# Rescheduling of the product, degree and layer-norm stages across batches, with a retained copy of x

A Trainium2 kernel in raw Bass, reviewed for correctness before it was run.

## The reference

~~~python
import numpy as np
import jax
import jax.numpy as jnp
def _softmax(x, axis=-1):
    return jax.nn.softmax(x, axis=axis)
def _gelu(x):
    return jax.nn.gelu(x, approximate=True)
def _silu(x):
    return jax.nn.silu(x)
def _sigmoid(x):
    return jax.nn.sigmoid(x)
def _layernorm(x, axis=-1, eps=1e-05):
    m = jnp.mean(x, axis=axis, keepdims=True)
    v = jnp.var(x, axis=axis, keepdims=True)
    return (x - m) / jnp.sqrt(v + eps)
def _scatter_add(tgt, idx, src, axis=0):
    return tgt.at[idx].add(src)
def _segment_sum(src, seg, n):
    return jax.ops.segment_sum(src, seg, n)
kernel_name = 'mk_adj_resnorm_d1_adj_r2_8ff179'
def setup_inputs(seed: int=0):
    np.random.seed(seed)
    _w = jnp.asarray
    def _rec_inputs():
        import jax
        import jax.numpy as jnp
        _gk = jax.random.key(seed)
        x = -0.000929 + 1 * jax.random.normal(jax.random.fold_in(_gk, 1), (8, 2048, 64), jnp.float32)
        _w = (1.0 + jnp.arange(2048, dtype=jnp.float32)) ** (-0.5)
        _w = _w / _w.mean()
        _pij = jnp.clip(0.00390625 * _w[:, None] * _w[None, :], 0.0, 1.0)
        _a = jax.random.uniform(jax.random.fold_in(_gk, 2), (8, 2048, 2048)) < _pij
        _a = jnp.logical_or(_a, jnp.eye(2048, dtype=bool))
        _af = _a.astype(jnp.float32)
        _af = _af * jax.random.uniform(jax.random.fold_in(_gk, 3), (8, 2048, 2048), jnp.float32, 0.05, 1)
        adj = _af
        return (x, adj)
    x, adj = _rec_inputs()
    def _L0_gnn_setup():
        import jax, jax.numpy as jnp
        import numpy as np
        B, N, C, R = (4, 2048, 64, 16)
        EPS = 1e-12
        key = jax.random.key(seed)
        k_x, k_w, k_u = jax.random.split(key, 3)
        x = jax.random.normal(k_x, (B, N, C), dtype=jnp.float32)
        W = jax.random.uniform(k_w, (B, N, N), dtype=jnp.float32)
        U = 0.01 * jax.random.normal(k_u, (N, R), dtype=jnp.float32)
        w_scale = jnp.asarray(1.0, dtype=jnp.float32)
        return {'x': x, 'W': W, 'U': U, 'w_scale': w_scale}
    _L0_gnn_all = _L0_gnn_setup()
    _L0_gnn_in = {k: v for k, v in _L0_gnn_all.items() if k in ('U', 'w_scale')}
    del _L0_gnn_all
    return {'x': x, 'adj': adj, 'L0_gnn_U': _L0_gnn_in['U'], 'L0_gnn_w_scale': _L0_gnn_in['w_scale']}
def reference(x, adj, L0_gnn_U, L0_gnn_w_scale):
    import jax
    import jax.numpy as jnp
    def _L0_gnn_ref(x, W, U, w_scale):
        import jax, jax.numpy as jnp
        import numpy as np
        B, N, C, R = (4, 2048, 64, 16)
        EPS = 1e-12
        Ws = 0.5 * (W + jnp.swapaxes(W, -1, -2))
        A = jax.nn.sigmoid(U @ U.T)
        K = Ws * A[None, :, :]
        deg = jnp.maximum(K.sum(axis=-1), EPS)
        d = jax.lax.rsqrt(deg)
        K = K * d[:, :, None] * d[:, None, :]
        return w_scale * jnp.einsum('bnm,bmc->bnc', K, x)
    x = _layernorm(x + _L0_gnn_ref(x, adj, L0_gnn_U, L0_gnn_w_scale), axis=-1)
    return x
_drawn_inputs = setup_inputs
def setup_inputs(seed=0):
    import zlib
    import numpy as np
    out = dict(_drawn_inputs(seed))
    spreads = {}
    factors = {'L0_gnn_U': 64.0}
    for name, (base, spread) in spreads.items():
        noise = np.random.default_rng([zlib.crc32(name.encode()), seed]).standard_normal(out[name].shape)
        drawn = base * np.exp(spread * noise) if base else spread * noise
        out[name] = jnp.asarray(drawn.astype(out[name].dtype))
    for name, factor in factors.items():
        out[name] = (out[name] * factor).astype(out[name].dtype)
    return out
~~~

## The kernel before

This version passed the check below.

~~~python
from contextlib import ExitStack
import numpy as np
import concourse.bass as bass
from concourse import mybir
ALU = mybir.AluOpType
ACT = mybir.ActivationFunctionType
F32 = mybir.dt.float32
F32R = mybir.dt.float32r
AX_X = mybir.AxisListType.X
P = 128
G = 4
UW = G * P
DEG_EPS = 1e-12
LN_EPS = 1e-5
STEPS = [(1, 0), (1, 1), (0, 0), (2, 0), (3, 1), (3, 0), (2, 1), (3, 2), (2, 2), (3, 3)]
HALF0_STEP = 6
LOADS = [u for i, j in STEPS for u in (((i, j), (j, i)) if i != j else ((i, j),))]
PAIRS = [((1, 0), (0, 1)), ((0, 0), (1, 1)), ((0, 2), (0, 3)), ((1, 2), (1, 3)),
         ((2, 0), (3, 1)), ((3, 0), (2, 1)), ((3, 2), (2, 3)), ((2, 2), (3, 3))]
PAIR_OF = {u: q for q, pair in enumerate(PAIRS) for u in pair}
def lower_width(step, r):
    i, j = STEPS[step]
    return UW if i != j else P * (r + 1)
def upper_rows(step):
    return G if STEPS[step][0] != STEPS[step][1] else G - 1
LOWER = [(s, r) for s in range(len(STEPS)) for r in range(G)]
UPPER = [(s, r) for s in range(len(STEPS)) for r in range(upper_rows(s))]
NL, NU, NQ = len(LOWER), len(UPPER), len(PAIRS)
UPPERS_TO = [sum(upper_rows(t) for t in range(s + 1)) for s in range(len(STEPS))]
A_AT = [sum(lower_width(*g) for g in LOWER[:n]) for n in range(NL + 1)]
CARRIED = range(4, NQ)
CARRIED_PARTS = [4, 4, 3, 3, 2]
OWN_PARTS = {8: 4, 9: 4, 10: 8}
YT_STEP = 5
Y_COPY_STEP = 4
def kernel_body(nc, x, adj, u, w_scale, out):
    B, N, C = x.shape
    R = u.shape[1]
    NC = N // P
    NU_SIDE = N // UW
    assert N == NU_SIDE * UW and 2 * C == P and 4 * R <= P and NU_SIDE == 4
    with ExitStack() as ctx:
        def sb(name, shape, dt=F32, scope=ctx):
            return scope.enter_context(nc.sbuf_tensor(name, shape, dt))
        def sem(name):
            return ctx.enter_context(nc.semaphore(name))
        with ExitStack() as early:
            ut_a = sb("ut_a", [P, N], F32R, early)
            ut_b = sb("ut_b", [P, N], F32R, early)
            stack_a = sb("stack_a", [P, NC, P], F32, early)
            stack_b = sb("stack_b", [P, NC, P], F32, early)
        place = [(2, 2), (3, 3), (3, 2), (2, 3)]
        place += [n for n in LOADS if n not in place]
        K = {n: sb(f"k_{n[0]}{n[1]}", [P, G, UW]) for n in place}
        A = sb("gate", [P, A_AT[NL]])
        xt = sb("xt", [P, NC, C])
        z = sb("z", [P, NC, C])
        h = sb("h", [P, NC, C])
        y_sb = sb("y_sb", [P, 2, UW])
        ident = sb("ident", [P, P])
        deg_parts = sb("deg_parts", [P, NC, 5])
        deg = sb("deg", [P, NC])
        d = sb("d", [P, NC])
        f = sb("f", [P, NC])
        minus_half = sb("minus_half", [P, NC])
        mean = sb("mean", [P, NC])
        var = sb("var", [P, NC])
        rstd = sb("rstd", [P, NC])
        ws = sb("ws", [P, 1])
        u_sb = h[:, :, :].rearrange("p n c -> p (n c)")[:, 0:NC * R].rearrange("p (n r) -> p n r", n=NC)
        tw = ctx.enter_context(nc.psum_tensor("tw", [P, 2, UW], F32))
        kt = ctx.enter_context(nc.psum_tensor("kt", [P, 2, UW], F32))
        yp = ctx.enter_context(nc.psum_tensor("yp", [P, 2, UW], F32))
        yt = ctx.enter_context(nc.psum_tensor("yt", [P, 2, UW], F32))
        loaded = {n: sem(f"loaded_{n[0]}{n[1]}") for n in LOADS}
        u_loaded, ws_loaded, x_loaded, out_stored = sem("u_loaded"), sem("ws_loaded"), sem("x_loaded"), sem("out_stored")
        const_ready, ident_ready = sem("const_ready"), sem("ident_ready")
        high_ready, stack_ready = sem("high_ready"), sem("stack_ready")
        ut_done, ut_copied = sem("ut_done"), sem("ut_copied")
        uu_done, gate_ready = sem("uu_done"), sem("gate_ready")
        tw_done, sum_done, lower_done = sem("tw_done"), sem("sum_done"), sem("lower_done")
        kt_done, upper_done = sem("kt_done"), sem("upper_done")
        deg_summed, deg_ready, d_ready, z_ready = sem("deg_summed"), sem("deg_ready"), sem("d_ready"), sem("z_ready")
        prod_done, y_copied, yt_done = sem("prod_done"), sem("y_copied"), sem("yt_done")
        f_ready, y_scaled, h_ready = sem("f_ready"), sem("y_scaled"), sem("h_ready")
        h_summed, mean_ready, centered, squared = sem("h_summed"), sem("mean_ready"), sem("centered"), sem("squared")
        sq_summed, var_ready, rstd_ready, normed = sem("sq_summed"), sem("var_ready"), sem("rstd_ready"), sem("normed")
        first_unit = {m: min(q for q, pair in enumerate(PAIRS) for n in pair if n[1] == m) for m in range(NU_SIDE)}
        last_unit = {m: max(q for q, pair in enumerate(PAIRS) for n in pair if n[1] == m) for m in range(NU_SIDE)}
        def rows_of(t, b):
            return t[b, :, :].rearrange("(n p) c -> p n c", p=P)
        def per_row(v, n0, n1):
            return v[:, n0:n1].unsqueeze(2).broadcast_to([P, n1 - n0, C])
        block = ctx.enter_context(nc.Block())
        @block.sync
        def _(sp):
            def load_unit(b, n):
                i, j = n
                src = adj[b, i * UW:(i + 1) * UW, j * UW:(j + 1) * UW].rearrange("(g p) m -> p g m", p=P)
                sp.dma_start(K[n][:, :, :], src).then_inc(loaded[n], 16)
            sp.dma_start(u_sb, u.rearrange("(n p) r -> p n r", p=P)).then_inc(u_loaded, 16)
            for n in LOADS:
                if n in ((3, 2), (2, 3)):
                    sp.wait_ge(ut_done, 8)
                if n in ((2, 2), (3, 3)):
                    sp.wait_ge(uu_done, NL)
                load_unit(0, n)
            with sp.Fori(1, B) as b:
                passed = -1
                for n in LOADS:
                    if PAIR_OF[n] > passed:
                        passed = PAIR_OF[n]
                        sp.wait_ge(prod_done, b * NQ + (passed + 1 - NQ))
                    load_unit(b, n)
                sp.wait_ge(normed, b)
                sp.dma_start(rows_of(out, b - 1), h[:, :, :]).then_inc(out_stored, 16)
            sp.wait_ge(normed, B)
            sp.dma_start(rows_of(out, B - 1), h[:, :, :]).then_inc(out_stored, 16)
            sp.wait_ge(out_stored, 16 * B)
        @block.gpsimd
        def _(pool):
            nc.gpsimd.memset(ident[:, :], 0.0).then_inc(const_ready, 1)
            pool.wait_ge(const_ready, 1)
            nc.gpsimd.affine_select(out=ident[:, :], in_=ident[:, :], compare_op=ALU.not_equal, fill=1.0,
                                    base=0, pattern=[[-1, P]], channel_multiplier=1).then_inc(ident_ready, 1)
            nc.gpsimd.memset(minus_half[:, :], -0.5).then_inc(const_ready, 1)
            pool.wait_ge(const_ready, 2)
            def norm(b):
                pool.wait_ge(y_scaled, 2 * b + 2)
                nc.gpsimd.tensor_tensor(h[:, :, :], h[:, :, :], xt[:, :, :], ALU.add).then_inc(h_ready, 1)
                pool.wait_ge(mean_ready, b + 1)
                nc.gpsimd.tensor_tensor(h[:, :, :], h[:, :, :], per_row(mean, 0, NC),
                                        ALU.add).then_inc(centered, 1)
                pool.wait_ge(var_ready, b + 1)
                nc.gpsimd.tensor_tensor(rstd[:, :], var[:, :], minus_half[:, :], ALU.pow).then_inc(rstd_ready, 1)
                pool.wait_ge(rstd_ready, b + 1)
                nc.gpsimd.tensor_tensor(h[:, :, :], h[:, :, :], per_row(rstd, 0, NC),
                                        ALU.mult).then_inc(normed, 1)
            def degrees(b, half):
                pool.wait_ge(deg_ready, 2 * b + half + 1)
                s = slice(8 * half, 8 * half + 8)
                nc.gpsimd.tensor_tensor(d[:, s], deg[:, s], minus_half[:, s], ALU.pow).then_inc(d_ready, 1)
            degrees(0, 0)
            degrees(0, 1)
            with pool.Fori(1, B) as b:
                norm(b - 1)
                degrees(b, 0)
                degrees(b, 1)
            norm(B - 1)
        @block.tensor
        def _(pe):
            def transpose_adjacency(b, s, r, first):
                i, j = STEPS[s]
                g = s * G + r
                if r == 0:
                    pe.wait_ge(loaded[(j, i)], b * 16 + 16)
                if not (first and g < 2):
                    pe.wait_ge(sum_done, b * NL + (g - 1))
                for c in range(lower_width(s, r) // P):
                    t = pe.transpose(tw[:, g % 2, c * P:(c + 1) * P], K[(j, i)][:, c, r * P:(r + 1) * P],
                                     ident[:, :])
                t.then_inc(tw_done, 1)
            def transpose_rows(b, s, r, first):
                i, j = STEPS[s]
                g = UPPER.index((s, r))
                if r == 0:
                    pe.wait_ge(lower_done, b * NL + G * (s + 1))
                if not (first and g < 2):
                    pe.wait_ge(upper_done, b * NU + (g - 1))
                chunks = range(G) if i != j else range(r + 1, G)
                for k, c in enumerate(chunks):
                    t = pe.transpose(kt[:, g % 2, k * P:(k + 1) * P], K[(i, j)][:, c, r * P:(r + 1) * P],
                                     ident[:, :])
                t.then_inc(kt_done, 1)
            def product(b, q, c, first=False):
                if c == 0:
                    half = max(n[0] for n in PAIRS[q]) // 2
                    if q in (0, 4):
                        pe.wait_ge(z_ready, 2 * b + half + 1)
                    if q == 0 and not first:
                        pe.wait_ge(y_copied, 2 * b)
                for n, m in PAIRS[q]:
                    at = (m % 2) * C
                    t = pe.matmul(yp[at:at + C, m // 2, :], z[:, n * G + c, :], K[(n, m)][:, c, :],
                                  start=(q == first_unit[m] and c == 0), stop=(q == last_unit[m] and c == G - 1))
                if c == G - 1:
                    t.then_inc(prod_done, 1)
            def transpose_y(b, first):
                for k in range(2):
                    pe.wait_ge(y_copied, 2 * b + (k + 1))
                    if k == 0 and not first:
                        pe.wait_ge(y_scaled, 2 * b)
                    for c in range(G):
                        t = pe.transpose(yt[:, k, c * P:(c + 1) * P], y_sb[:, k, c * P:(c + 1) * P], ident[:, :])
                    t.then_inc(yt_done, 1)
            def outer_product(g):
                s, r = LOWER[g]
                i, j = STEPS[s]
                if g >= 2:
                    pe.wait_ge(gate_ready, g - 1)
                w = lower_width(s, r)
                pe.matmul(yt[:, g % 2, 0:w], ut_a[:, (i * G + r) * P:(i * G + r + 1) * P],
                          ut_b[:, j * UW:j * UW + w], start=True, stop=True).then_inc(uu_done, 1)
            def steps(b, first):
                carried = [(q, c) for q in CARRIED for c in range(G)]
                own = [(q, c) for q in range(NQ) if q not in CARRIED for c in range(G)]
                for s in range(len(STEPS) + 1):
                    parts = []
                    if s < len(CARRIED_PARTS) and not first:
                        parts = [(b - 1, *p) for p in carried[:CARRIED_PARTS[s]]]
                        carried = carried[CARRIED_PARTS[s]:]
                    elif s in OWN_PARTS:
                        parts = [(b, *p) for p in own[:OWN_PARTS[s]]]
                        own = own[OWN_PARTS[s]:]
                    if first and s < 8:
                        for g in range(5 * s, 5 * s + 5):
                            outer_product(g)
                    if s == YT_STEP and not first:
                        transpose_y(b - 1, False)
                    ups = upper_rows(s - 1) if s else 0
                    for r in range(G + 1):
                        if r < G and s < len(STEPS):
                            transpose_adjacency(b, s, r, first)
                        for part in parts[r * len(parts) // G:(r + 1) * len(parts) // G]:
                            product(*part, first=first)
                        if s and 1 <= r <= ups:
                            transpose_rows(b, s - 1, r - 1, first)
            pe.wait_ge(ident_ready, 1)
            for k, (src, dst) in enumerate([(stack_a, yp), (stack_a, yt), (stack_b, tw), (stack_b, kt)]):
                if k % 2 == 0:
                    pe.wait_ge(stack_ready, k // 2 + 1)
                for n in range(8):
                    t = pe.transpose(dst[:, n // G, (n % G) * P:(n % G + 1) * P], src[:, 8 * (k % 2) + n, :],
                                     ident[:, :])
                    if n % G == G - 1:
                        t.then_inc(ut_done, 1)
            pe.wait_ge(ut_copied, 8)
            steps(0, True)
            with pe.Fori(1, B) as b:
                steps(b, False)
            for q in CARRIED:
                for c in range(G):
                    product(B - 1, q, c)
            transpose_y(B - 1, False)
        @block.scalar
        def _(act):
            def gate_row(g):
                w = lower_width(*LOWER[g])
                act.wait_ge(uu_done, g + 1)
                nc.scalar.activation(A[:, A_AT[g]:A_AT[g] + w], yt[:, g % 2, 0:w],
                                     ACT.Sigmoid).then_inc(gate_ready, 1)
            def upper_row(b, s, r):
                i, j = STEPS[s]
                g = UPPER.index((s, r))
                c0, part = (0, i) if i != j else (P * (r + 1), 4)
                n = j * G + r
                act.wait_ge(kt_done, b * NU + (g + 1))
                nc.scalar.activation(K[(j, i)][:, r, c0:UW], kt[:, g % 2, 0:UW - c0], ACT.Copy,
                                     accum_out=deg_parts[:, n, part:part + 1]).then_inc(upper_done, 1)
            def copy_y(b):
                act.wait_ge(prod_done, b * NQ + NQ)
                for k in range(2):
                    nc.scalar.activation(y_sb[:, k, :], yp[:, k, :], ACT.Copy).then_inc(y_copied, 1)
            def square(b):
                act.wait_ge(centered, b + 1)
                nc.scalar.activation(y_sb[:, :, :].rearrange("p k w -> p (k w)"),
                                     h[:, :, :].rearrange("p n c -> p (n c)"), ACT.Square).then_inc(squared, 1)
            def load_x(b):
                act.dma_start(xt[:, :, :], rows_of(x, b)).then_inc(x_loaded, 16)
            def steps(b, first):
                for s in range(len(STEPS) + 1):
                    if first and s < 8:
                        for g in range(5 * s, 5 * s + 5):
                            gate_row(g)
                    for r in range(upper_rows(s - 1) if s else 0):
                        upper_row(b, s - 1, r)
                    if first:
                        continue
                    if s == Y_COPY_STEP:
                        act.wait_ge(sq_summed, b - 1) if False else None
                        copy_y(b - 1)
                    if s == 6:
                        act.wait_ge(h_ready, b)
                        load_x(b)
                    if s == 7:
                        square(b - 1)
            act.dma_start(ws[:, :], w_scale.partition_broadcast(P)).then_inc(ws_loaded, 16)
            load_x(0)
            act.wait_ge(ut_done, 8)
            for k in range(4):
                src = (tw, kt)[k // 2]
                nc.scalar.activation(ut_b[:, k * UW:(k + 1) * UW], src[:, k % 2, :], ACT.Copy).then_inc(ut_copied, 1)
            steps(0, True)
            with act.Fori(1, B) as b:
                steps(b, False)
            copy_y(B - 1)
            square(B - 1)
        @block.vector
        def _(dve):
            def add_row(b, g):
                s, r = LOWER[g]
                w = lower_width(s, r)
                row = K[STEPS[s]][:, r, 0:w]
                if r == 0:
                    dve.wait_ge(loaded[STEPS[s]], b * 16 + 16)
                dve.wait_ge(tw_done, b * NL + (g + 1))
                nc.vector.tensor_tensor(row, tw[:, g % 2, 0:w], row, ALU.add).then_inc(sum_done, 1)
            def gate_product(b, g, first):
                s, r = LOWER[g]
                i, j = STEPS[s]
                w = lower_width(s, r)
                row = K[(i, j)][:, r, 0:w]
                if first:
                    dve.wait_ge(gate_ready, g + 1)
                dve.wait_ge(sum_done, b * NL + (g + 1))
                nc.vector.tensor_tensor_reduce(row, row, A[:, A_AT[g]:A_AT[g] + w], 1.0, 0.0, ALU.mult, ALU.add,
                                               deg_parts[:, i * G + r, j:j + 1]).then_inc(lower_done, 1)
            def make_z(b, half, first):
                n0, n1 = 8 * half, 8 * half + 8
                top = len(STEPS) - 1 if half else HALF0_STEP
                dve.wait_ge(lower_done, b * NL + G * (top + 1))
                dve.wait_ge(upper_done, b * NU + UPPERS_TO[top])
                nc.vector.tensor_reduce(deg[:, n0:n1], deg_parts[:, n0:n1, :], AX_X, ALU.add).then_inc(deg_summed, 1)
                dve.wait_ge(deg_summed, 2 * b + (half + 1))
                nc.vector.tensor_scalar(deg[:, n0:n1], deg[:, n0:n1], 0.5, DEG_EPS, ALU.mult,
                                        ALU.max).then_inc(deg_ready, 1)
                dve.wait_ge(d_ready, 2 * b + (half + 1))
                dve.wait_ge(x_loaded, b * 16 + 16)
                if not first:
                    dve.wait_ge(prod_done, b * NQ)
                nc.vector.tensor_tensor(z[:, n0:n1, :], xt[:, n0:n1, :], per_row(d, n0, n1),
                                        ALU.mult).then_inc(z_ready, 1)
            def scale_y(b, first):
                nc.vector.tensor_scalar(f[:, :], d[:, :], ws[:, 0:1], 0.5, ALU.mult, ALU.mult).then_inc(f_ready, 1)
                dve.wait_ge(f_ready, b + 1)
                if not first:
                    dve.wait_ge(out_stored, b * 16)
                for k in range(2):
                    dve.wait_ge(yt_done, 2 * b + (k + 1))
                    src = yt[:, k, :].rearrange("p (c half e) -> p half c e", c=G, half=2)
                    fk = f[:, 8 * k:8 * k + 8].rearrange("p (half c) -> p half c", half=2).unsqueeze(3)
                    dst = h[:, 8 * k:8 * k + 8, :].rearrange("p (half c) e -> p half c e", half=2)
                    nc.vector.tensor_tensor(dst, src, fk.broadcast_to([P, 2, G, C]),
                                            ALU.mult).then_inc(y_scaled, 1)
            def row_mean(b):
                dve.wait_ge(h_ready, b + 1)
                nc.vector.tensor_reduce(mean[:, :], h[:, :, :], AX_X, ALU.add).then_inc(h_summed, 1)
                dve.wait_ge(h_summed, b + 1)
                nc.vector.tensor_scalar(mean[:, :], mean[:, :], -1.0 / C, None, ALU.mult).then_inc(mean_ready, 1)
            def row_var(b):
                dve.wait_ge(squared, b + 1)
                nc.vector.tensor_reduce(var[:, :], y_sb[:, :, :].rearrange("p k (n c) -> p (k n) c", c=C), AX_X,
                                        ALU.add).then_inc(sq_summed, 1)
                dve.wait_ge(sq_summed, b + 1)
                nc.vector.tensor_scalar(var[:, :], var[:, :], 1.0 / C, LN_EPS, ALU.mult,
                                        ALU.add).then_inc(var_ready, 1)
            def steps(b, first):
                for g in range(NL + 1):
                    if g < NL:
                        add_row(b, g)
                    if g:
                        gate_product(b, g - 1, first)
                    if g == G * 6 and not first:
                        scale_y(b - 1, False)
                    if g == G * 7 and not first:
                        row_mean(b - 1)
                    if g == G * 8 - 2 and not first:
                        row_var(b - 1)
                    if g == G * 8:
                        make_z(b, 0, first)
                make_z(b, 1, first)
            nc.vector.memset(deg_parts[:, :, :], 0.0)
            nc.vector.memset(stack_a[:, :, 4 * R:P], 0.0)
            nc.vector.memset(stack_b[:, :, 4 * R:P], 0.0)
            dve.wait_ge(u_loaded, 16)
            for part, t in ((0, stack_a), (2, stack_a), (0, stack_b), (1, stack_b)):
                last = nc.vector.tensor_copy(t[:, :, part * R:(part + 1) * R].bitcast(F32R), u_sb)
            last.then_inc(high_ready, 1)
            dve.wait_ge(high_ready, 1)
            high = stack_a[:, :, 0:R]
            for t, parts in ((stack_a, (1, 3)), (stack_b, (2, 3))):
                for part in parts:
                    last = nc.vector.tensor_tensor(t[:, :, part * R:(part + 1) * R], u_sb, high, ALU.subtract)
                last.then_inc(stack_ready, 1)
            for k in range(4):
                dve.wait_ge(ut_done, k + 1)
                nc.vector.tensor_copy(ut_a[:, k * UW:(k + 1) * UW], (yp, yt)[k // 2][:, k % 2, :]).then_inc(ut_copied, 1)
            dve.wait_ge(ws_loaded, 16)
            steps(0, True)
            with dve.Fori(1, B) as b:
                steps(b, False)
            scale_y(B - 1, False)
            row_mean(B - 1)
            row_var(B - 1)
_INS = ["x", "adj", "L0_gnn_U", "L0_gnn_w_scale"]
def kernel(**inputs):
    import concourse.bacc as bacc
    from concourse.bass_utils import run_bass_kernel_spmd
    nc = bacc.Bacc("TRN2", target_bir_lowering=False, num_devices=1, dynamic_dma_scratch_size=4096)
    arrays, args = {}, []
    for name in _INS:
        a = np.ascontiguousarray(inputs[name])
        if a.ndim == 0:
            a = a.reshape(1)
        arrays[f"in_{name}_dram"] = a
        args.append(nc.dram_tensor(f"in_{name}_dram", a.shape, mybir.dt.from_np(a.dtype), kind="ExternalInput").ap())
    shape = inputs["x"].shape
    args.append(nc.dram_tensor("out_dram", shape, mybir.dt.from_np(np.dtype("float32")), kind="ExternalOutput").ap())
    kernel_body(nc, *args)
    result = run_bass_kernel_spmd(nc, [arrays], core_ids=[0])
    return result.results[0]["out_dram"]
~~~

## The change

The change carries more of each batch's product into the next batch's steps. Pairs 0 and 1 run at steps 9 and 10 of their own batch, and pairs 2 to 7 run during steps 0 to 6 of the next. Degree summing is split from making `z`, and the GpSimd norm is split into add, center and divide, so that neither chain blocks the row stream of additions and gate products. ScalarE keeps a copy of x in `x_keep` for the residual, which frees `xt` to receive the next batch early.

~~~diff
--- before.py
+++ after.py
@@ -27,13 +27,14 @@
 UPPER = [(s, r) for s in range(len(STEPS)) for r in range(upper_rows(s))]
 NL, NU, NQ = len(LOWER), len(UPPER), len(PAIRS)
 UPPERS_TO = [sum(upper_rows(t) for t in range(s + 1)) for s in range(len(STEPS))]
 A_AT = [sum(lower_width(*g) for g in LOWER[:n]) for n in range(NL + 1)]
-CARRIED = range(4, NQ)
-CARRIED_PARTS = [4, 4, 3, 3, 2]
-OWN_PARTS = {8: 4, 9: 4, 10: 8}
-YT_STEP = 5
-Y_COPY_STEP = 4
+OWN = 2
+CARRIED_PARTS = [8, 4, 2, 3, 3, 2, 2]
+OWN_PARTS = [0] * 9 + [4, 4]
+LAST_CARRIED_STEP = len(CARRIED_PARTS) - 1
+KEEP_STEP, SQUARE_STEP, XLOAD_STEP = 8, 9, 2
+SCALE_Y_AT, MEAN_AT, VAR_AT, DEG0_AT, Z0_AT = 30, 34, 38, 32, 35
 def kernel_body(nc, x, adj, u, w_scale, out):
     B, N, C = x.shape
     R = u.shape[1]
     NC = N // P
@@ -53,8 +54,9 @@
         place += [n for n in LOADS if n not in place]
         K = {n: sb(f"k_{n[0]}{n[1]}", [P, G, UW]) for n in place}
         A = sb("gate", [P, A_AT[NL]])
         xt = sb("xt", [P, NC, C])
+        x_keep = sb("x_keep", [P, NC, C])
         z = sb("z", [P, NC, C])
         h = sb("h", [P, NC, C])
         y_sb = sb("y_sb", [P, 2, UW])
         ident = sb("ident", [P, P])
@@ -73,8 +75,9 @@
         yp = ctx.enter_context(nc.psum_tensor("yp", [P, 2, UW], F32))
         yt = ctx.enter_context(nc.psum_tensor("yt", [P, 2, UW], F32))
         loaded = {n: sem(f"loaded_{n[0]}{n[1]}") for n in LOADS}
         u_loaded, ws_loaded, x_loaded, out_stored = sem("u_loaded"), sem("ws_loaded"), sem("x_loaded"), sem("out_stored")
+        x_kept = sem("x_kept")
         const_ready, ident_ready = sem("const_ready"), sem("ident_ready")
         high_ready, stack_ready = sem("high_ready"), sem("stack_ready")
         ut_done, ut_copied = sem("ut_done"), sem("ut_copied")
         uu_done, gate_ready = sem("uu_done"), sem("gate_ready")
@@ -124,14 +127,17 @@
             nc.gpsimd.affine_select(out=ident[:, :], in_=ident[:, :], compare_op=ALU.not_equal, fill=1.0,
                                     base=0, pattern=[[-1, P]], channel_multiplier=1).then_inc(ident_ready, 1)
             nc.gpsimd.memset(minus_half[:, :], -0.5).then_inc(const_ready, 1)
             pool.wait_ge(const_ready, 2)
-            def norm(b):
+            def add_x(b):
                 pool.wait_ge(y_scaled, 2 * b + 2)
-                nc.gpsimd.tensor_tensor(h[:, :, :], h[:, :, :], xt[:, :, :], ALU.add).then_inc(h_ready, 1)
+                pool.wait_ge(x_kept, b + 1)
+                nc.gpsimd.tensor_tensor(h[:, :, :], h[:, :, :], x_keep[:, :, :], ALU.add).then_inc(h_ready, 1)
+            def center(b):
                 pool.wait_ge(mean_ready, b + 1)
                 nc.gpsimd.tensor_tensor(h[:, :, :], h[:, :, :], per_row(mean, 0, NC),
                                         ALU.add).then_inc(centered, 1)
+            def divide(b):
                 pool.wait_ge(var_ready, b + 1)
                 nc.gpsimd.tensor_tensor(rstd[:, :], var[:, :], minus_half[:, :], ALU.pow).then_inc(rstd_ready, 1)
                 pool.wait_ge(rstd_ready, b + 1)
                 nc.gpsimd.tensor_tensor(h[:, :, :], h[:, :, :], per_row(rstd, 0, NC),
@@ -142,12 +148,16 @@
                 nc.gpsimd.tensor_tensor(d[:, s], deg[:, s], minus_half[:, s], ALU.pow).then_inc(d_ready, 1)
             degrees(0, 0)
             degrees(0, 1)
             with pool.Fori(1, B) as b:
-                norm(b - 1)
+                add_x(b - 1)
                 degrees(b, 0)
+                center(b - 1)
+                divide(b - 1)
                 degrees(b, 1)
-            norm(B - 1)
+            add_x(B - 1)
+            center(B - 1)
+            divide(B - 1)
         @block.tensor
         def _(pe):
             def transpose_adjacency(b, s, r, first):
                 i, j = STEPS[s]
@@ -173,11 +183,10 @@
                                      ident[:, :])
                 t.then_inc(kt_done, 1)
             def product(b, q, c, first=False):
                 if c == 0:
-                    half = max(n[0] for n in PAIRS[q]) // 2
                     if q in (0, 4):
-                        pe.wait_ge(z_ready, 2 * b + half + 1)
+                        pe.wait_ge(z_ready, 2 * b + q // 4 + 1)
                     if q == 0 and not first:
                         pe.wait_ge(y_copied, 2 * b)
                 for n, m in PAIRS[q]:
                     at = (m % 2) * C
@@ -201,31 +210,30 @@
                 w = lower_width(s, r)
                 pe.matmul(yt[:, g % 2, 0:w], ut_a[:, (i * G + r) * P:(i * G + r + 1) * P],
                           ut_b[:, j * UW:j * UW + w], start=True, stop=True).then_inc(uu_done, 1)
             def steps(b, first):
-                carried = [(q, c) for q in CARRIED for c in range(G)]
-                own = [(q, c) for q in range(NQ) if q not in CARRIED for c in range(G)]
+                carried = [(b - 1, q, c) for q in range(OWN, NQ) for c in range(G)]
+                own = [(b, q, c) for q in range(OWN) for c in range(G)]
                 for s in range(len(STEPS) + 1):
                     parts = []
-                    if s < len(CARRIED_PARTS) and not first:
-                        parts = [(b - 1, *p) for p in carried[:CARRIED_PARTS[s]]]
-                        carried = carried[CARRIED_PARTS[s]:]
-                    elif s in OWN_PARTS:
-                        parts = [(b, *p) for p in own[:OWN_PARTS[s]]]
-                        own = own[OWN_PARTS[s]:]
+                    if s <= LAST_CARRIED_STEP and not first:
+                        at = sum(CARRIED_PARTS[:s])
+                        parts += carried[at:at + CARRIED_PARTS[s]]
+                    at = sum(OWN_PARTS[:s])
+                    parts += own[at:at + OWN_PARTS[s]]
                     if first and s < 8:
                         for g in range(5 * s, 5 * s + 5):
                             outer_product(g)
-                    if s == YT_STEP and not first:
-                        transpose_y(b - 1, False)
                     ups = upper_rows(s - 1) if s else 0
                     for r in range(G + 1):
                         if r < G and s < len(STEPS):
                             transpose_adjacency(b, s, r, first)
                         for part in parts[r * len(parts) // G:(r + 1) * len(parts) // G]:
                             product(*part, first=first)
                         if s and 1 <= r <= ups:
                             transpose_rows(b, s - 1, r - 1, first)
+                        if s == LAST_CARRIED_STEP + 1 and r == 1 and not first:
+                            transpose_y(b - 1, False)
             pe.wait_ge(ident_ready, 1)
             for k, (src, dst) in enumerate([(stack_a, yp), (stack_a, yt), (stack_b, tw), (stack_b, kt)]):
                 if k % 2 == 0:
                     pe.wait_ge(stack_ready, k // 2 + 1)
@@ -237,9 +245,9 @@
             pe.wait_ge(ut_copied, 8)
             steps(0, True)
             with pe.Fori(1, B) as b:
                 steps(b, False)
-            for q in CARRIED:
+            for q in range(OWN, NQ):
                 for c in range(G):
                     product(B - 1, q, c)
             transpose_y(B - 1, False)
         @block.scalar
@@ -264,8 +272,14 @@
             def square(b):
                 act.wait_ge(centered, b + 1)
                 nc.scalar.activation(y_sb[:, :, :].rearrange("p k w -> p (k w)"),
                                      h[:, :, :].rearrange("p n c -> p (n c)"), ACT.Square).then_inc(squared, 1)
+            def keep_x(b, first):
+                act.wait_ge(x_loaded, b * 16 + 16)
+                if not first:
+                    act.wait_ge(h_ready, b)
+                nc.scalar.activation(x_keep[:, :, :].rearrange("p n c -> p (n c)"),
+                                     xt[:, :, :].rearrange("p n c -> p (n c)"), ACT.Copy).then_inc(x_kept, 1)
             def load_x(b):
                 act.dma_start(xt[:, :, :], rows_of(x, b)).then_inc(x_loaded, 16)
             def steps(b, first):
                 for s in range(len(STEPS) + 1):
@@ -275,22 +289,25 @@
                     for r in range(upper_rows(s - 1) if s else 0):
                         upper_row(b, s - 1, r)
                     if first:
                         continue
-                    if s == Y_COPY_STEP:
-                        act.wait_ge(sq_summed, b - 1) if False else None
+                    if s == XLOAD_STEP:
+                        act.wait_ge(z_ready, 2 * b)
+                        act.wait_ge(x_kept, b)
+                        load_x(b)
+                    if s == LAST_CARRIED_STEP:
                         copy_y(b - 1)
-                    if s == 6:
-                        act.wait_ge(h_ready, b)
-                        load_x(b)
-                    if s == 7:
+                    if s == KEEP_STEP:
+                        keep_x(b, False)
+                    if s == SQUARE_STEP:
                         square(b - 1)
             act.dma_start(ws[:, :], w_scale.partition_broadcast(P)).then_inc(ws_loaded, 16)
             load_x(0)
             act.wait_ge(ut_done, 8)
             for k in range(4):
                 src = (tw, kt)[k // 2]
                 nc.scalar.activation(ut_b[:, k * UW:(k + 1) * UW], src[:, k % 2, :], ACT.Copy).then_inc(ut_copied, 1)
+            keep_x(0, True)
             steps(0, True)
             with act.Fori(1, B) as b:
                 steps(b, False)
             copy_y(B - 1)
@@ -314,17 +331,19 @@
                     dve.wait_ge(gate_ready, g + 1)
                 dve.wait_ge(sum_done, b * NL + (g + 1))
                 nc.vector.tensor_tensor_reduce(row, row, A[:, A_AT[g]:A_AT[g] + w], 1.0, 0.0, ALU.mult, ALU.add,
                                                deg_parts[:, i * G + r, j:j + 1]).then_inc(lower_done, 1)
-            def make_z(b, half, first):
+            def sum_degrees(b, half):
                 n0, n1 = 8 * half, 8 * half + 8
                 top = len(STEPS) - 1 if half else HALF0_STEP
                 dve.wait_ge(lower_done, b * NL + G * (top + 1))
                 dve.wait_ge(upper_done, b * NU + UPPERS_TO[top])
                 nc.vector.tensor_reduce(deg[:, n0:n1], deg_parts[:, n0:n1, :], AX_X, ALU.add).then_inc(deg_summed, 1)
                 dve.wait_ge(deg_summed, 2 * b + (half + 1))
                 nc.vector.tensor_scalar(deg[:, n0:n1], deg[:, n0:n1], 0.5, DEG_EPS, ALU.mult,
                                         ALU.max).then_inc(deg_ready, 1)
+            def make_z(b, half, first):
+                n0, n1 = 8 * half, 8 * half + 8
                 dve.wait_ge(d_ready, 2 * b + (half + 1))
                 dve.wait_ge(x_loaded, b * 16 + 16)
                 if not first:
                     dve.wait_ge(prod_done, b * NQ)
@@ -359,16 +378,19 @@
                     if g < NL:
                         add_row(b, g)
                     if g:
                         gate_product(b, g - 1, first)
-                    if g == G * 6 and not first:
+                    if g == SCALE_Y_AT and not first:
                         scale_y(b - 1, False)
-                    if g == G * 7 and not first:
+                    if g == DEG0_AT:
+                        sum_degrees(b, 0)
+                    if g == MEAN_AT and not first:
                         row_mean(b - 1)
-                    if g == G * 8 - 2 and not first:
+                    if g == Z0_AT:
+                        make_z(b, 0, first)
+                    if g == VAR_AT and not first:
                         row_var(b - 1)
-                    if g == G * 8:
-                        make_z(b, 0, first)
+                sum_degrees(b, 1)
                 make_z(b, 1, first)
             nc.vector.memset(deg_parts[:, :, :], 0.0)
             nc.vector.memset(stack_a[:, :, 4 * R:P], 0.0)
             nc.vector.memset(stack_b[:, :, 4 * R:P], 0.0)
~~~

## The check

The check is the build for the chip, then a run in the instruction-level simulator with its race detector on. The run must end, and the outputs must be finite and agree with the reference within bounds. The ways it can end:

A. it passes
B. a data race: two accesses to the same memory (SBUF, PSUM or DRAM) that nothing orders, a PSUM bank conflict among them
C. a semaphore race: a wait that different increments can meet, or an increment or clear that is not ordered with a wait and can change what the wait sees
D. deadlock or hang: instructions wait on each other for ever, whether the build finds the cycle, the simulator stops, or the run times out
E. NaN or inf turns up in an output or on the way
F. wrong values: finite, but they differ from the reference by more than the check allows
G. a read of memory that was never written or still holds another tile's data, or an access out of bounds
H. the build refuses the kernel: no space, an operand or instruction that the hardware rules do not allow, or a check of the builder such as low-precision accumulation
I. the chip stops the program with an error

## The review, before the run

**SBUF space.**
- Per partition, `K` takes 131072 B and the gate takes 17408 × 4 = 69632 B.
- `xt`, `x_keep`, `z`, `h` and `y_sb` take 20480 B, and the small tensors about 1.3 KB. The total is about 222.5 KB.
- The Trainium skill's SBUF page gives 224 KiB active less the descriptor scratch. Scratch is set to 4096, which leaves 225280 B if that figure is per partition. It fits with under 3 KB to spare.

**Product schedule.**
- `CARRIED_PARTS` sums to 24 = 6 pairs × 4, and `OWN_PARTS` to 8 = 2 × 4. The order of q is unchanged, so `prod_done` keeps its meaning.
- q4 ends in step 1, q5 in step 3, q6 in step 4 and q7 in step 6. The transposes that need the loads gated by those pairs come in steps 3, 5, 7 and 8. Pairs 0 and 1 finish in the previous trip. No load is awaited before its product is issued.
- `q // 4` selects the same z half as the old expression at q = 0 and q = 4.

**yp, yt and y_sb.**
- `product(b, 0, 0)` still waits `y_copied` 2b before restarting bank 0. Bank 1 restarts at q = 2, later on the same engine.
- `copy_y` waits for all eight pairs. `transpose_y` at step 7 waits for that copy and for `y_scaled` of the previous batch.
- `square` overwrites `y_sb` only after `centered`, which follows the chain `yt_done`, `y_scaled`, `h_ready`, `mean_ready`.
- The next `copy_y` is behind `row_var`. DVE waits `sq_summed` before `make_z(b, 1)`, and ACT waits `z_ready` at step 2.

**xt and x_keep.**
- `load_x(b)` waits `z_ready` 2b, so both z halves have read `xt`, and `x_kept` b, so the copy has read it.
- `keep_x(b)` waits for the load and for `h_ready` b, so `add_x(b-1)` has finished with `x_keep`.
- `add_x(b-1)` waits `x_kept` b, met by the first copy or by the previous trip. Only one x load is ever in flight on its semaphore.

**d, deg and deg_parts.**
- `scale_y` at g = 30 reads `d` and waits `f_ready` before g = 32 raises `deg_ready`. The old `d` is therefore read before GpSimd overwrites it.
- The earlier `make_z` reads of `d` are complete through `z_ready`, the products and `yt_done`.
- Steps 7 to 9 write only rows of units 2 and 3 in `deg_parts`, so summing half 0 at g = 32 is complete and disjoint. `UPPERS_TO[6]` is 26.

**Deadlock, the place that deserves the least trust.**
- GpSimd runs `add_x`, `degrees(b,0)`, `center`, `divide`, `degrees(b,1)`. DVE feeds these at g = 30, 32, 34, 38 and the end, in the same order.
- At g = 30 DVE waits for `transpose_y`, which PE issues at step 7, r = 1. That needs lower row 27 (g = 28) and ACT's step 6, both earlier.
- At g = 35 DVE waits `d_ready` 2b+1, which comes before `center` on GpSimd. It also waits for all old products, which PE finished in step 6.
- PE at step 9 waits `z_ready` 2b+1. DVE needs `tw_done` 36 for g = 35, and that is issued in step 8.
- At g = 38 DVE waits `squared`. ACT first needs `upper_row(b, 8, 2)`, which PE issues at step 9, r = 3, after a transpose needing `sum_done` 38. DVE has issued row 38 by then, so the count is 39, and `lower_done` 36 has also passed.
- `center` needs only the mean from g = 34. `keep_x` at ACT step 8 needs only the x load issued at step 2 and `h_ready`, which follows g = 30. No cycle remains.

**First trip and tail.**
- `keep_x(0, True)` writes `x_keep` before any read, after ACT's `ut_copied` increments.
- The first trip skips carried parts and `transpose_y`.
- The tail runs q = 2 to 7, then y, scale, mean, square and divide. `out_stored` guards `h`.

**Numerics.** The residual copy is fp32 and the arithmetic is unchanged.

Chances: A 88%, B 4%, C 1%, D 3%, E 0.5%, F 1%, G 0.5%, H 1.5%, I 0.5%.

Forecast: A.

## The result

The version passed the check.

## An earlier try

An earlier version of this change deadlocked:

~~~text
DeadlockException: Deadlock detected!
simulate(): machine quiescent with 28 timeline(s) still parked — deadlock:
  core 0 I-1535: parked on DeviceAcquire { device: Engine { engine: Activation, component: WAIT_STAGE }, role: OTHER, parts: DeviceParts { mask: 65535, mode: 0 } }
  core 0 I-1535: parked on SemWait { wait: SyncWait { sync_type: semaphore, id: 132, ant_name: Some("kt_done"), wait_mode: sem_ge_imm, wait_value: Some(27), wait_reg: None }, receive_overhead_ns: 8 }
  core 0 I-1537: parked on DeviceAcquire { device: Engine { engine: Activation, component: WAIT_STAGE }, role: OTHER, parts: DeviceParts { mask: 65535, mode: 0 } }
  core 0 I-1539: parked on DeviceAcquire { device: Engine { engine: Activation, component: WAIT_STAGE }, role: OTHER, parts: DeviceParts { mask: 65535, mode: 0 } }
  core 0 I-1541: parked on DeviceAcquire { device: Engine { engine: Activation, component: WAIT_STAGE }, role: OTHER, parts: DeviceParts { mask: 65535, mode: 0 } }
  core 0 I-1543: parked on DeviceAcquire { device: Engine { engine: Activation, component: WAIT_STAGE }, role: OTHER, parts: DeviceParts { mask: 65535, mode: 0 } }
[cut]
~~~

From that version to this one:

~~~diff
--- before.py
+++ after.py
@@ -29,9 +29,10 @@
 UPPERS_TO = [sum(upper_rows(t) for t in range(s + 1)) for s in range(len(STEPS))]
 A_AT = [sum(lower_width(*g) for g in LOWER[:n]) for n in range(NL + 1)]
 OWN = 2
-CARRIED_PARTS = [6, 2, 3, 4, 3, 3, 3]
-OWN_PARTS = [0] * 8 + [2, 2, 4]
+CARRIED_PARTS = [8, 4, 2, 3, 3, 2, 2]
+OWN_PARTS = [0] * 9 + [4, 4]
 LAST_CARRIED_STEP = len(CARRIED_PARTS) - 1
+KEEP_STEP, SQUARE_STEP, XLOAD_STEP = 8, 9, 2
 SCALE_Y_AT, MEAN_AT, VAR_AT, DEG0_AT, Z0_AT = 30, 34, 38, 32, 35
 def kernel_body(nc, x, adj, u, w_scale, out):
     B, N, C = x.shape
@@ -289,15 +290,15 @@
                         upper_row(b, s - 1, r)
                     if first:
                         continue
-                    if s == 2:
+                    if s == XLOAD_STEP:
                         act.wait_ge(z_ready, 2 * b)
                         act.wait_ge(x_kept, b)
                         load_x(b)
                     if s == LAST_CARRIED_STEP:
                         copy_y(b - 1)
-                    if s == SCALE_Y_AT // G + 1:
+                    if s == KEEP_STEP:
                         keep_x(b, False)
-                    if s == MEAN_AT // G + 1:
+                    if s == SQUARE_STEP:
                         square(b - 1)
             act.dma_start(ws[:, :], w_scale.partition_broadcast(P)).then_inc(ws_loaded, 16)
             load_x(0)
~~~

## Why

The riskiest place is PE's wait for `z_ready` against DVE's row order, and the earlier try decides it. The diff between the two versions changes only `CARRIED_PARTS` and `OWN_PARTS` in effect: `SCALE_Y_AT // G + 1` was already 8, `MEAN_AT // G + 1` already 9, and the x load already at step 2.

**The earlier deadlock.** `OWN_PARTS = [0] * 8 + [2, 2, 4]` put two products in step 8, which the slice `parts[r * len(parts) // G:(r + 1) * len(parts) // G]` places at r = 1 and r = 3.

- On PE, step 8, r = 1 issues the transpose for row 33, then `product(b, 0, 0)`, then `transpose_rows(b, 7, 0)`. Row 34 comes at r = 2 and row 35 at r = 3.
- On DVE, `add_row` of 34 comes before `add_row` of 35, and `make_z(b, 0, first)` follows at `Z0_AT` = 35.
- So PE waits for `z_ready` 2b+1. DVE waits for `tw_done` of row 34, which lies behind that product.

The printed wait agrees. `NU` is 36, so a `kt_done` value of 27 belongs to trip 0. It is `UPPER` index 26, which is (7, 0), the transpose directly behind the blocked product. No PE or DVE line is among those printed, so their side is read from the code.

**Why it now holds.** `OWN_PARTS = [0] * 9 + [4, 4]` puts the first own product at step 9, r = 0. Row 35 is transposed at step 8, r = 3, so nothing before g = 35 depends on that product. In the version before, z came at g = 32 and its product directly after row 32's transpose. Delaying z to 35 therefore required delaying the product.

**Carried products against loads.** The old `[6, 2, 3, 4, 3, 3, 3]` left pair 4's last part in step 3, behind that step's first transpose. That transpose waits for `loaded[(0, 2)]`. SP issues that load after (2, 0), whose load waits for pair 4's `prod_done`. By the code this closes a second cycle from trip 1 on (not run, since trip 0 stopped first). The new list ends pair 4 in step 1, pair 5 in step 3, pair 6 in step 4 and pair 7 in step 6. Their loads are needed in steps 3, 5, 7 and 8.

**y back to rows.** PE issues `transpose_y` at step 7, r = 1, after `transpose_rows(b, 6, 0)`, which needs `lower_done` 28 in the trip. DVE reaches that count at g = 28, and `scale_y` sits at 30. With `SCALE_Y_AT` at 27, DVE would wait for `yt_done` before raising that count (not run).

**x_keep and xt.** `keep_x` waits `x_loaded` and `act.wait_ge(h_ready, b)`, so `add_x(b - 1)` has read the old copy. Without the second wait, ScalarE could overwrite `x_keep` under GpSimd's read (not run). `load_x` waits `z_ready` 2b and `x_kept` b, which cover both readers of `xt`.

**y_sb.** `copy_y(b)` needs all eight pairs. Pair 4 waits for `z_ready` 2b+2, which DVE raises after `row_var(b - 1)` has waited for `sq_summed`. This covers the loop and the tail.

**Space.** The tensors total 222468 bytes a partition. The build accepted them.

**Not settled.** No run isolates one of the two list changes, and nothing shows whether the rescheduling is faster.

## On a chip

No chip run is shown. The Trainium skill's PSUM page says a same-bank, same-quadrant collision raises an error and mostly corrupts colliding reads; here the counted waits on `tw`, `kt`, `yt` and `yp` keep engines apart, but the pass shows this only as far as the simulator models those accesses. Real timing and the accuracy of GpSimd's `ALU.pow` on a chip rest on nothing shown.

## The review in hindsight

The review was right, and the deciding step was "PE at step 9 waits `z_ready` 2b+1. DVE needs `tw_done` 36 for g = 35, and that is issued in step 8." That is the dependence on which the earlier try deadlocked. It also traced the second risk by listing where q4 to q7 end against steps 3, 5, 7 and 8, which the earlier part list would have failed at step 3. Naming the deadlock chain as the least trusted place was correct.

One argument is narrower than it should be. For `y_sb` the review rests on "ACT waits `z_ready` at step 2", but the tail calls `copy_y(B - 1)` without passing through that step. What covers both is PE's own `z_ready` wait in front of pair 4, reached through `prod_done`. The conclusion stands.

## What to carry to other kernels

When work moves between in-order engine queues, write down for each wait the last item its producer needs, follow it back through the other queues, and check that whatever the waiting engine itself issues in that chain comes earlier in its own queue. Moving a producer later, as `make_z` moved from g = 32 to 35, means every consumer's place must be checked again. Check loads too: a product that frees a buffer must be issued before the first instruction in its queue that waits for the buffer's refill or for a load queued behind that refill, as (0, 2) was behind (2, 0). For a semaphore that counts one per item, a printed wait value less one, divided by the count per trip, gives the trip as quotient and the index of the item waited for as remainder.
